# A change to a kernel

A Trainium2 kernel in raw Bass. Each change is traced through the code before it is run; then its result is given, and at the end why.

## The inputs

From the reference program:

~~~python
kernel_name = 'mk_vit_tower_cls_d1_tok_img768_r4_b27b77'
~~~

The reference program's inputs, by name, type and shape:

~~~text
x: float32 [64, 3, 224, 224]
cls_tok: float32 [1, 1, 192]
L0_tok_W_proj: float32 [192, 768]
L0_tok_b_proj: float32 [192]
L0_attn_wq: float32 [4, 192, 192]
L0_attn_wk: float32 [4, 192, 192]
L0_attn_wv: float32 [4, 192, 192]
L0_attn_wo: float32 [4, 192, 192]
L0_attn_w_gate: float32 [192, 768]
L0_attn_w_up: float32 [192, 768]
L0_ffn_gate_w: float32 [192, 4]
L0_ffn_gate_b: float32 [4]
L0_ffn_gate_center: float32 [4]
L0_ffn_w1: float32 [4, 192, 768]
L0_ffn_b1: float32 [4, 768]
L0_ffn_w2: float32 [4, 768, 192]
L0_ffn_b2: float32 [4, 192]
~~~

## The kernel

This version passes the check below. Parts that the changes do not touch are left out, as marked.

~~~python
from contextlib import ExitStack
import concourse.bass as bass
from concourse import mybir
F32 = mybir.dt.float32
F16 = mybir.dt.float16
U32 = mybir.dt.uint32
I32 = mybir.dt.int32
ALU = mybir.AluOpType
ACT = mybir.ActivationFunctionType
AX_X = mybir.AxisListType.X
IMGS = 64
PAIR = 2
STEPS = IMGS // PAIR
TOK = 197
TP = PAIR * TOK
D = 192
KB = 96
DB = D // KB
PATCH = 768
PKT = PATCH // 128
Z_BLOCKS = ((0, 128), (128, D - 128))
E = 4
HD = 16
G = E * D // KB
HG = KB // HD
HU = HG // 2
HP = HG // 2
QKP = E * D // 128
OB = E * D // 128
TERMS = ((0, 0), (1, 0), (1, 1), (2, 1), (3, 2), (4, 2), (4, 3), (5, 3))
KS, QS = 3, 2
VW = 2 * HD + 1
WIN = 64
# ... lines 34 to 47 stand in the diff
MASK_ID = 16384.0
LN_EPS = 1e-5
TOKENS = IMGS * TOK
# ... lines 51 to 54 left out
CAP = TOKENS + TS
# ... lines 56 to 60 left out
TPP = TP + 128 - ROWS[1]
W1N, W2N = 2 * 2 * HID, 2 * HM * D
WREC = W1N + W2N
def tile_of(tt):
# ... lines 65 to 71 stand in the diff
              masks, before, ids0, fill, table, out):
    rec_d = nc.dram_tensor("rec_d", (REC_ROWS, REC), F32, kind="Internal").ap()
    wx_d = nc.dram_tensor("wx_d", (E, 128, WREC), F16, kind="Internal").ap()
    bx_d = nc.dram_tensor("bx_d", (E, 2, D), F16, kind="Internal").ap()
    with ExitStack() as ctx:
        def sb(name, shape, dt=F32):
            return ctx.enter_context(nc.sbuf_tensor(name, shape, dt))
        attention = ExitStack()
        def sb1(name, shape, dt=F32):
            return attention.enter_context(nc.sbuf_tensor(name, shape, dt))
        def sem(name):
            return ctx.enter_context(nc.semaphore(name))
        ident_s = sb("ident_s", [128, 128])
# ... lines 85 to 89 left out
        wqkv_s = sb1("wqkv_s", [128, 2, 3, 2, E * D], F16)
        wgu_s = sb1("wgu_s", [128, 2, OB, 2 * D], F16)
        w1_s = sb1("w1_s", [128, 2, 2, E, HID], F16)
        w2_s = sb1("w2_s", [128, 2, E, HM, D], F16)
        gate_s = sb1("gate_s", [128, 2, 2, E], F16)
        b2_s = sb1("b2_s", [E, 2, D], F16)
        tok_bias_s = sb1("tok_bias_s", [128, 2, D])
# ... lines 97 to 103 stand in the diff
        z = sb1("z", [128, 4, D])
        rec = sb1("rec", [128, 4, REC])
        h, z2 = rec[:, :, 0:D], rec[:, :, D:IDC]
        rec_id = rec[:].bitcast(U32)[:, :, IDC]
        zt1 = sb1("zt1", [128, 3, TP], F16)
        zt2 = sb1("zt2", [128, 3, TPP], F16)
# ... lines 110 to 114 left out
        qt_f = sb1("qt_f", [128, 2 * QKP * TP], F16)
        kt_f = sb1("kt_f", [128, max(2 * QKP * TP, 2 * G * 2 * D)], F16)
        stacks_f = sb1("stacks_f", [128, (KS * HG + QS * HP) * TP], F16)
        v_f = sb1("v_f", [128, PAIR * 3 * E * 12 * VW], F16)
        qt = qt_f[:].rearrange("p (g s t) -> p g s t", s=2, g=QKP)
        kt = kt_f[:, 0:2 * QKP * TP].rearrange("p (g s t) -> p g s t", s=2, g=QKP)
        kst = stacks_f[:, 0:KS * HG * TP].rearrange("p (b h t) -> p b h t", b=KS, h=HG)
# ... lines 122 to 139 stand in the diff
        o_e = w2_s[:].rearrange("p s e m d -> p (s e m d)").bitcast(F32)[:, 0:2 * 4 * 2 * D].rearrange(
            "p (b t d) -> p b t d", b=2, t=4)
        lg = sb1("lg", [128, 4, E])
        top = sb1("top", [128, 4, 1])
        onehot = sb1("onehot", [128, 4, E], F16)
# ... lines 145 to 151 left out
        x_raw = sb1("x_raw", [128, PKT, TP])[:]
        bank = [ctx.enter_context(nc.psum_tensor(f"bank{n}", [128, 512], F32)) for n in range(8)]
        const_in = sem("const_in")
        stage_in = sem("stage_in")
        x_in = sem("x_in")
        y_out = sem("y_out")
        split_hi = sem("split_hi")
        split_lo = sem("split_lo")
        merge_mm = sem("merge_mm")
# ... lines 161 to 167 stand in the diff
        nums = sorted(s.num for s in S.values())
        assert nums == list(range(nums[0], nums[0] + len(nums)))
        per_turn = range(nums[0], nums[-1] + 1)
# ... lines 171 to 193 left out
        def product(psum, passes):
            for n, (stat, mov) in enumerate(passes):
                mm = nc.tensor.matmul(psum, stat, mov, start=(n == 0), stop=(n == len(passes) - 1))
            return mm
        PATCH_BANK, PATCH_PARTS = 7, 6
# ... lines 199 to 205 stand in the diff
            return bank[PROJ_BANK[n]][:, 0:2 * D if proj[n][0] == "v" else TP]
        def proj_target(n, part):
            kind, j = proj[n]
            if kind == "v":
                half, img, _, _ = tile_of(j // 2)
                return v[:, img, 2 * half, 24 * (j % 2):24 * (j % 2) + 24, part * HD:part * HD + HD]
            return (kt if kind == "k" else qt)[:, j, part, :]
# ... lines 213 to 217 left out
        def project_in(pe, n):
            kind, j = proj[n]
            if kind == "v":
                _, _, c0, _ = tile_of(j // 2)
# ... lines 222 to 228 left out
            product(proj_psum(n), passes).then_inc(S["proj_mm"], 1)
        def project_hi(act, n, first=0):
            act.wait_ge(S["proj_mm"], n - first + 1)
            nc.scalar.activation(proj_target(n, 0), proj_src(n), ACT.Copy, scale=proj_scale(n)
                                 ).then_inc(S["proj_hi"], 1)
        def project_lo(dve, n, first=0):
            dve.wait_ge(S["proj_hi"], n - first + 1)
            nc.vector.scalar_tensor_tensor(out=proj_target(n, 1), in0=proj_src(n), scalar=proj_scale(n),
                                           in1=proj_target(n, 0), op0=ALU.mult, op1=ALU.subtract
                                           ).then_inc(S["proj_lo"], 1)
        def stack_queries(sp, g, done):
            j0, p = place_of(g)
            for b in range(3):
                sp.dma_start(qst[32 * b:32 * b + 32, g % QS], qt[32 * p:32 * p + 32, j0:j0 + HP, (0, 0, 1)[b]]
                             ).then_inc(S[done], 16)
        def stack_keys(sp, g, done):
            j0, p = place_of(g)
            for b in range(3):
                for a in range(2):
                    r0, k0 = 32 * b + HD * a, 32 * p + HD * a
                    sp.dma_start(kst[r0:r0 + HD, g % KS, a:HG:2], kt[k0:k0 + HD, j0:j0 + HP, (0, 1, 0)[b]]
                                 ).then_inc(S[done], 16)
        def patch_part(pe, n):
            tt, part = divmod(n, PATCH_PARTS)
            _, _, c0, rows = tile_of(tt)
# ... lines 254 to 258 left out
            for p in range(size * part, size * part + size):
                mm = nc.tensor.matmul(patch_psum(tt), *passes[p], start=(p == 0), stop=(p == len(passes) - 1))
            if part == PATCH_PARTS - 1:
                mm.then_inc(S["patch_mm"], 1)
        def turn(pe, z, ready, b, blk, done):
            f0, fn = Z_BLOCKS[blk]
            for tt in range(4):
                _, _, c0, rows = tile_of(tt)
                if blk == 0:
                    pe.wait_ge(S[ready], tt + 1)
                mm = nc.tensor.transpose(bank[b][0:fn, c0:c0 + rows], z[0:rows, tt, f0:f0 + fn],
                                         ident_s[0:rows, 0:rows])
            mm.then_inc(S[done], 1)
        def high_of(act, b, blk, target, done, his):
            fn = Z_BLOCKS[blk][1]
            act.wait_ge(S[done], blk + 1)
            nc.scalar.copy(target[0:fn, 2 * blk, 0:TP], bank[b][0:fn, 0:TP]).then_inc(S[his], 1)
# ... lines 276 to 288 left out
        def moments(chain, src, tt):
            half, img, _, rows = tile_of(tt)
# ... lines 291 to 301 left out
        def normalise(dve, times, src, z, ready, tt):
            half, _, _, rows = tile_of(tt)
# ... lines 304 to 312 left out
        def logits(b):
            for tt in range(4):
                c0 = tile_of(tt)[2]
                mm = product(bank[b][:, E * tt:E * tt + E],
# ... lines 317 to 371 left out
        with nc.Block() as block:
            @block.sync
            def _(sp):
# ... lines 375 to 401 left out
            def _(act):
# ... lines 403 to 413 left out
            def _(dve):
                for n, (stage, c0, cols, rows, _, target, scale, _) in enumerate(splits):
                    dve.wait_ge(split_hi, n + 1)
                    nc.vector.scalar_tensor_tensor(out=target(1), in0=stage[0:rows, c0:c0 + cols],
                                                   scalar=scale, in1=target(0), op0=ALU.mult,
                                                   op1=ALU.subtract).then_inc(split_lo, 1)
                for g in range(OB):
                    dve.wait_ge(split_hi, len(splits) + g + 1)
                    nc.vector.scalar_tensor_tensor(out=wgu_s[:, 1, g, :], in0=bank[g][:, 0:2 * D],
                                                   scalar=WSCALE, in1=wgu_s[:, 0, g, :], op0=ALU.mult,
                                                   op1=ALU.subtract).then_inc(split_lo, 1)
                dve.wait_ge(split_hi, len(splits) + OB + 1)
                nc.vector.tensor_tensor(x_s[:, 1], x_raw, x_s[:, 0], ALU.subtract).then_inc(split_lo, 1)
# ... lines 427 to 432 left out
            def _(pe):
                pe.wait_ge(const_in, 16 * 2)
                for g in range(OB):
                    parts = [(m, e, k) for m, (b, e) in enumerate(TERMS) if b == g for k in range(DB)]
                    for n, (m, e, k) in enumerate(parts):
                        mm = nc.tensor.matmul(bank[g][:, 0:2 * D], wo_raw[:, k, m, :], wgu_raw[:, e * DB + k, :],
                                              start=(n == 0), stop=(n == len(parts) - 1))
                    mm.then_inc(merge_mm, 1)
        with nc.Block() as block:
            @block.sync
            def _(sp):
                sp.dma_start(x_raw, x_t[1]).then_inc(x_in, 16)
                sp.wait_ge(wx_out, 16 * (3 * E + 2))
                sp.wait_ge(S["dve_zeroed"], 1)
                sp.wait_ge(S["proj_lo"], 2 * HP)
                stack_queries(sp, 0, "stacked_next")
                stack_keys(sp, 0, "stacked_next")
                sp.wait_ge(S["stacked_next"], 16 * 9)
            @block.tensor
            def _(pe):
# ... lines 453 to 457 left out
                for n in range(NV, len(proj)):
                    before = [m for m in range(NV, n) if PROJ_BANK[m] == PROJ_BANK[n]]
                    if before:
                        pe.wait_ge(S["proj_lo"], before[-1] - NV + 1)
                    project_in(pe, n)
            @block.scalar
            def _(act):
# ... lines 465 to 468 left out
                act.wait_ge(x_in, 32)
# ... lines 470 to 472 left out
            def _(pool):
                inverse_std(pool, 0)
            @block.vector
            def _(dve):
                nc.vector.memset(stacks_f[:], 0.0).then_inc(S["dve_zeroed"], 1)
# ... lines 478 to 487 left out
                    low_of(dve, 4 + blk, blk, zt1, "z1t_hi", "z1t_lo")
                for n in range(NV, len(proj)):
                    project_lo(dve, n, NV)
# ... lines 491 to 500 stand in the diff
        SR, TR = 3, 3
        T_BANK, O_BANK, OT_BANK = SR, SR + TR, 7
        GU_BANKS = [u % SR for u in range(UNITS - SR, UNITS)] + [T_BANK] * (SR == 3)
# ... lines 504 to 520 stand in the diff
        Z2_MOMENTS, Z2_NORMS = {1: 0, 2: 1, 3: 2, 4: 3}, {6: (0, 1), 7: (2, 3)}
# ... lines 522 to 537 stand in the diff
            if 0 <= n < half:
                return range(n, n + PATCH_RATE)
            n -= PATCH_RATE * PATCH_GAP
            return range(n, n + PATCH_RATE) if half <= n < 2 * half else ()
        def ot_bank(e, blk):
            return bank[O_BANK if (e, blk) == (1, 1) else OT_BANK]
        with nc.Fori(0, STEPS, hint_back_edge=True) as i:
            with nc.Block(no_gpsimd_drain=True) as block:
                @block.sync
# ... lines 547 to 566 stand in the diff
                    stack_keys(sp, 0, "stacked_next")
                    sp.wait_ge(S["stacked_next"], 16 * 9)
# ... lines 569 to 635 stand in the diff
                        for tt in range(4):
                            _, _, c0, rows = tile_of(tt)
                            mm = nc.tensor.transpose(ot_bank(e, blk)[:, c0:c0 + rows],
                                                     o_e[0:rows, e, tt, 128 * blk:128 * blk + 128],
                                                     ident_s[0:rows, 0:rows])
                        mm.then_inc(S["ot_mm"], 1)
                    def gate_up(tt, b):
                        _, _, c0, rows = tile_of(tt)
                        for s, zi in ((0, 0), (0, 1), (1, 0)):
                            mm = nc.tensor.matmul(bank[GU_BANKS[tt]][0:rows, 0:2 * D], ot[:, b, zi, c0:c0 + rows],
# ... lines 646 to 648 left out
                    def gate_first(tt):
                        if tt == 0:
                            pe.wait_ge(S["ot_lo"], 3)
                        if tt < SR:
                            pe.wait_ge(S["p_ready"], UNITS - SR + tt + 1)
                        else:
                            pe.wait_ge(S["pt_lo"], UNITS)
                        for b in range(OB // 2):
                            gate_up(tt, b)
                    def project_next(n):
                        before = [m for m in range(NV, n) if PROJ_BANK[m] == PROJ_BANK[n]]
                        if n == NV:
                            pe.wait_ge(S["z1t_lo"], 2)
                        if before:
                            pe.wait_ge(S["proj_lo"], before[-1] + 1)
# ... lines 664 to 670 stand in the diff
                            scores(s)
                        for n in V_STEPS.get(s, ()):
                            before = [m for m in range(n) if PROJ_BANK[m] == PROJ_BANK[n]]
                            if before:
                                pe.wait_ge(S["proj_lo"], before[-1] + 1)
                            project_in(pe, n)
                        if s in Z2_TURNS:
                            if Z2_TURNS[s] == 0:
                                pe.wait_ge(S["proj_lo"], NV)
# ... lines 680 to 687 left out
                        for n in patch_at(s):
                            if n == 0:
                                pe.wait_ge(S["pos_read"], 1)
                                pe.wait_ge(S["x_lo"], 1)
# ... lines 692 to 721 left out
                    for tt in range(4):
                        for b in range(OB // 2, OB):
                            if tt == 0:
                                pe.wait_ge(S["ot_lo"], b + 1)
                            mm = gate_up(tt, b)
                        mm.then_inc(S["gu_mm"], 1)
# ... lines 728 to 732 left out
                def _(act):
                    def ot_high(e, blk):
                        act.wait_ge(S["ot_mm"], 3 * e + blk + 1)
                        nc.scalar.copy(ot[:, 3 * e + blk, 0, :], ot_bank(e, blk)[:, 0:TP]).then_inc(S["ot_hi"], 1)
                    def squash(tt):
                        rows = tile_of(tt)[3]
                        act.wait_ge(S["gu_mm"], tt + 1)
                        nc.scalar.activation(sig[0:rows, tt, :], bank[GU_BANKS[tt]][0:rows, 0:D], ACT.Tanh,
                                             scale=0.5 * INV).then_inc(S["sig_ready"], 1)
# ... lines 742 to 760 stand in the diff
                            ins.then_inc(S["p_ready"], 1)
                        for n in V_STEPS.get(s, ()):
                            project_hi(act, n)
                        if s - OT_HI in Z2_TURNS:
                            high_of(act, OT_BANK, Z2_TURNS[s - OT_HI], zt2, "z2t_mm", "z2t_hi")
                        if s - OT_HI in OT_STEPS:
# ... lines 767 to 769 left out
                    def cast_x(k):
                        if k == 0:
                            act.wait_ge(S["patch_mm"], 4)
                            act.wait_ge(x_in, 16 * i + 48)
                        nc.scalar.copy(x_s[:, 0, k], x_raw[:, k])
                    for g in range(G - 3, G):
                        act.wait_ge(S[f"stacked{g % 3}"], stacks_done(g))
# ... lines 777 to 790 left out
                def _(pool):
                    def divide(w):
# ... lines 793 to 796 left out
                        pool.wait_ge(S["o_copied"], w + 1)
                        nc.gpsimd.tensor_tensor(mine, o_raw[0:rows, w % 2, :, :, 0:HD],
                                                o_raw[0:rows, w % 2, :, :, HD:2 * HD],
                                                ALU.add).then_inc(S["o_summed"], 1)
                        pool.wait_ge(S["o_summed"], w + 1)
                        pool.wait_ge(S["o_rcp_ready"], w + 1)
# ... lines 803 to 815 stand in the diff
                @block.vector
                def _(dve):
# ... lines 818 to 824 stand in the diff
                    def invert_o(w):
                        rows = ROWS[w % 2]
                        dve.wait_ge(S["o_copied"], w + 1)
# ... lines 828 to 831 left out
                    def ot_low(e, blk):
                        dve.wait_ge(S["ot_hi"], 3 * e + blk + 1)
                        nc.vector.tensor_tensor(ot[:, 3 * e + blk, 1, :], ot_bank(e, blk)[:, 0:TP],
                                                ot[:, 3 * e + blk, 0, :], ALU.subtract).then_inc(S["ot_lo"], 1)
# ... lines 836 to 847 left out
                        nc.vector.tensor_tensor(h[0:rows, tt, :], h_in[0:rows, tt, :], gu, ALU.add)
                    for s in range(UNITS + LAG_LO):
                        w = window_at(s, LAG_OC)
# ... lines 851 to 879 stand in the diff
                        if s in Z2_MOMENTS:
                            moments(chain, h, Z2_MOMENTS[s])
                        for tt in Z2_NORMS.get(s, ()):
# ... lines 883 to 893 left out
                        done = [n for n in patch_at(s - PATCH_LAG) if (n + 1) % (2 * PATCH_PARTS) == 0]
# ... lines 895 to 924 left out
        with nc.Block() as block:
            @block.sync
            def _(sp):
                sp.wait_ge(wx_out, 16 * (3 * E + 2))
            @block.tensor
            def _(pe):
# ... lines 931 to 936 left out
            def _(act):
                act.wait_ge(x_in, 16 * (STEPS + 2))
# ... lines 939 to 941 left out
            def _(pool):
                inverse_std(pool, 0)
                scatter(pool)
                pool.wait_ge(scat, 64 * (STEPS + 1))
            @block.vector
            def _(dve):
# ... lines 948 to 1008 left out
        Z_BANK, H_BANK, HB, F_BANK = 0, 2, 3, 5
        def w1_of(j, s, blk, m):
            c0 = (2 * s + blk) * HID + 128 * m
            return wx_t[:, j % WS, c0:c0 + 128]
        def w2_of(j, s, m):
            c0 = W1N + (HM * s + m) * D
# ... lines 1015 to 1017 left out
        with nc.Block() as block:
            @block.sync
            def _(sp):
# ... lines 1021 to 1026 left out
                for j in range(NT):
                    r, w = j % RS, j % WS
                    row = sp.value_load(plan_i[0:1, j:j + 1], min_val=0, max_val=E * CAP)
# ... lines 1030 to 1043 left out
            def _(pe):
                def turn_tile(j):
# ... lines 1046 to 1048 left out
                    for blk in range(2):
                        for k in range(TK):
                            f0, fn = Z_BLOCKS[blk]
                            mm = nc.tensor.transpose(bank[Z_BANK + blk][0:fn, 128 * k:128 * k + 128],
# ... lines 1053 to 1085 left out
            def _(act):
# ... lines 1087 to 1105 left out
            def _(pool):
# ... lines 1107 to 1117 left out
            def _(dve):
                def zt_low(j):
                    dve.wait_ge(T["zt_hi"], 2 * j + 1)
                    nc.vector.tensor_tensor(zt_t[:, j % ZS, 1, :], bank[Z_BANK][:, 0:TS], zt_t[:, j % ZS, 0, :],
                                            ALU.subtract).then_inc(T["zt_lo"], 1)
                    dve.wait_ge(T["zt_hi"], 2 * j + 2)
                    nc.vector.tensor_tensor(zt_t[64:128, j % ZS, 2, :], bank[Z_BANK + 1][0:64, 0:TS],
                                            zt_t[0:64, j % ZS, 2, :], ALU.subtract).then_inc(T["zt_lo"], 1)
# ... lines 1126 to 1135 left out
                for j in range(NT):
                    for m in range(HM):
# ... lines 1138 to 1143 left out
                        nc.vector.tensor_tensor(ht[:, j % 2, 1, m, :], gel[:, a % GS, :], ht[:, j % 2, 0, m, :],
                                                ALU.subtract).then_inc(T["ht_lo"], 1)
# ... lines 1146 to 1150 left out
def layouts(x, cls_tok, L0_tok_W_proj, L0_tok_b_proj, L0_attn_wq, L0_attn_wk, L0_attn_wv, L0_attn_wo,
# ... lines 1152 to 1160 left out
    x_t = np.zeros((STEPS, 128, PKT, PAIR, TOK), f)
# ... lines 1162 to 1169 left out
    for g in range(G):
        j0, row = place_of(g)
        order[j0:j0 + HP, row] = HP * g + np.arange(HP)
    columns = (2 * HD * order.reshape(-1, 1) + np.arange(2 * HD)).reshape(-1)
    wq, wk, wv = (w.transpose(2, 0, 1).reshape(D, E * D) for w in (L0_attn_wq, L0_attn_wk, L0_attn_wv))
    wqkv = np.stack([packed(w) for w in (wq[:, columns], wk[:, columns], wv)], 1)
    wgu = np.concatenate([L0_attn_w_gate.T, L0_attn_w_up.T], 1)
    wo = np.zeros((D, 2 * E, 128), f)
    for m, (b, e) in enumerate(TERMS):
# ... lines 1179 to 1189 stand in the diff
    fill[:, REC:] = CAP * np.arange(E)
    c = np.ascontiguousarray
    return dict(
        x_t=x_t.reshape(STEPS, 128, PKT, TP),
# ... lines 1194 to 1206 left out
        masks=np.concatenate(masks, 1).astype(np.float16),
        before=np.stack([np.triu(np.ones((128, 128)), 1), np.ones((128, 128))], 1).astype(np.float16),
# ... lines 1209 to 1225 left out
~~~

## The check

Each version is built for the chip and then run in the instruction-level simulator with its race detector on. The run must end, and the outputs must be finite and agree with the reference within bounds. A version can fail by a data race, a semaphore race, a deadlock, NaN or inf, wrong values, a read of memory that it has not written, or a refusal by the build. The simulator fills memory that was never written with NaN and refuses most reads of bytes that still belong to an earlier tile.

## Change 1, to the kernel above

~~~diff
--- before.py
+++ after.py
@@ -34,14 +34,18 @@
 HID = 768
 HM = HID // 128
 ROWS = (128, TOK - 128)
-QW = (0, 128)
-EDGE = 4
-KW0 = (0, TOK - 128 - EDGE)
-KWN = (128, 128 + EDGE)
-EDGE_STEP = EDGE
-PTN = (HU * 128, HU * (TOK - 128) + EDGE)
-PT2 = (HU + 1) * (TOK - 128)
-UNITS = G * 8
+REST = TOK - 3 * WIN
+UQ = (0, 128 + REST, 128)
+UK = (0, TOK - 128, 129 - WIN)
+UKN = (128, 128, 128 + REST - UK[2])
+RM = 65
+UROWS = (128, 128, RM)
+UHEADS = (HU, HU, 1)
+LATE = WIN + REST
+RQ = HG * PAIR
+ZQ = 3 * WIN + REST + WIN
+PER = 7
+UNITS = G * PER
 WSCALE = 256.0
 INV = 1.0 / WSCALE
 MASKED = 61440.0
@@ -65,7 +69,8 @@
     half, img = tt // 2, tt % 2
     return half, img, TOK * img + 128 * half, ROWS[half]
 def unit_of(u):
-    return u // 8, u // 4 % 2, u // 2 % 2, u % 2
+    g, r = divmod(u, PER)
+    return g, 0 if r < 4 else 1 if r < 6 else 2, r // 2 % 2, r % 2
 def place_of(g):
     return HP * (g // 4), g % 4
 def vit_layer(nc, x_t, wp, tok_bias, wqkv, wo, wgu, gate_w, gate_bc, w1, b1, w2, b2, ident, mask_id,
@@ -97,7 +102,7 @@
         gate_bc_s = sb1("gate_bc_s", [128, 2, E])
         rank_s = sb1("rank_s", [128, E])
         mask_id_s = sb1("mask_id_s", [128, 128], F16)
-        masks_s = sb1("masks_s", [128, HU * sum(KWN)], F16)
+        masks_s = sb1("masks_s", [128, sum(h * n for h, n in zip(UHEADS, UKN))], F16)
         x_s = sb1("x_s", [128, 2, PKT, TP], F16)
         h_next = sb1("h_next", [128, 4, D])
         h_in = sb1("h_in", [128, 4, D])
@@ -122,18 +127,19 @@
         qst = stacks_f[:, KS * HG * TP:].rearrange("p (b h t) -> p b h t", b=QS, h=HP)
         v = v_f[:].rearrange("p (i n h c) -> p i n h c", i=PAIR, n=3, h=E * 12)
         XR, PR = 3, 4
-        OT_AT = PR * 2 * PT2 + XR * 256
-        p_s = sb1("p_s", [128, XR * HU * KWN[1]])
+        p_s = sb1("p_s", [128, XR * HU * 128])
         sig = p_s[:, 0:4 * D].rearrange("p (t d) -> p t d", t=4)
         smin = sb1("smin", [128, XR, HU])
-        pt_f = sb1("pt_f", [128, PR * 2 * HU * KWN[1]], F16)
+        pt_f = sb1("pt_f", [128, PR * 2 * HU * 128], F16)
         pt = pt_f[:].rearrange("p (r s n) -> p r s n", r=PR, s=2)
-        pt_late = w1_s[:].rearrange("p s b e n -> p (s b e n)")[:, 0:PR * 2 * PT2].rearrange(
-            "p (r s n) -> p r s n", r=PR, s=2)
-        edges = w1_s[:].rearrange("p s b e n -> p (s b e n)")[:, PR * 2 * PT2:PR * 2 * PT2 + XR * 256].bitcast(
-            F32).rearrange("p (r n) -> p r n", r=XR)
-        ot = w1_s[:].rearrange("p s b e n -> p (s b e n)")[:, OT_AT:OT_AT + 2 * OB * TP].rearrange(
-            "p (b c t) -> p b c t", b=OB, c=2)
+        freed = w1_s[:].rearrange("p s b e n -> p (s b e n)")
+        freed2 = w2_s[:].rearrange("p s e m d -> p (s e m d)")
+        PL_N, OT_N, QZ_N, RT_N = PR * 2 * HG * LATE, 2 * OB * TP, QS * HP * PAIR * ZQ, 2 * RQ * LATE
+        pt_late = freed[:, 0:PL_N].rearrange("p (r s h q) -> p r s h q", r=PR, s=2, h=HG)
+        ot = freed[:, PL_N:PL_N + OT_N].rearrange("p (b c t) -> p b c t", b=OB, c=2)
+        q_zeros = freed[:, PL_N + OT_N:PL_N + OT_N + QZ_N].rearrange("p (b h i n) -> p b h i n", b=QS, h=HP, i=PAIR)
+        OE_N = 2 * 2 * 4 * 2 * D
+        pt_rest = freed2[:, OE_N:OE_N + RT_N].rearrange("p (s h q) -> p s h q", s=2, h=RQ)
         gated = pt_f[:, 0:8 * D].bitcast(F32).rearrange("p (t d) -> p t d", t=4)
         o_raw = sb1("o_raw", [128, 2, PAIR, HG, VW])
         o_rcp = sb1("o_rcp", [128, 2, PAIR, HG, 1])
@@ -161,7 +167,7 @@
         scat = sem("scat")
         wx_out = sem("wx_out")
         names = """patch_mm embedded z1_ready z2_ready z1t_mm z1t_hi z1t_lo z2t_mm z2t_hi z2t_lo var_ready rstd_ready
-            dve_zeroed proj_mm proj_hi proj_lo v_dup stacked_next stacked0 stacked1 stacked2 scores_mm min_ready p_ready edge_ready pt_mm pt_hi pt_lo pv_mm
+            dve_zeroed proj_mm proj_hi proj_lo v_dup q_spread stacked_next stacked0 stacked1 stacked2 scores_mm min_ready p_ready pt_mm pt_hi pt_lo pv_mm
             o_copied o_summed o_rcp_ready o_ready ot_mm ot_hi ot_lo gu_mm sig_ready dve_own h_moved
             tail_ready lg_mm lg_read onehot_ready pos_mm pos_read pos_ready x_lo""".split()
         S = {n: sem(n) for n in names}
@@ -199,7 +205,7 @@
         def patch_psum(tt):
             return bank[PATCH_BANK][0:tile_of(tt)[3], D * (tt % 2):D * (tt % 2) + D]
         qk = [(kind, j) for j in range(QKP) for kind in ("k", "q")]
-        proj = [("v", j) for j in (0, 2, 1, 3, 4, 6, 5, 7)] + qk
+        proj = [("v", j) for j in (0, 2, 4, 6, 1, 3, 5, 7)] + qk
         NV = 8
         PROJ_BANK = [3, 4, 5, 6, 7, 6, 7, 7] + [4, 5, 4, 5, 4, 5, 6, 4, 5, 6, 4, 5]
         def proj_psum(n):
@@ -491,10 +497,10 @@
                 nc.vector.memset(zt2[:], 0.0)
                 nc.vector.memset(rec[:], 0.0)
                 nc.vector.memset(early[:], FAR)
-                nc.vector.memset(v[:, :, 1], 0.0)
                 dve.wait_ge(wx_out, 16 * (3 * E + 2))
                 nc.vector.memset(pt_late, 0.0)
-                nc.vector.memset(edges, 0.0)
+                nc.vector.memset(q_zeros, 0.0)
+                nc.vector.memset(pt_rest, 0.0)
         nc.all_engine_barrier(sems_to_clear=per_turn)
         def stacks_done(g):
             return 16 * sum(9 if m > 0 else 0 for m in range(g % 3, g + 1, 3))
@@ -504,17 +510,24 @@
         def o_bank(rows):
             return bank[O_BANK][0:rows, 0:PAIR * HG * VW].rearrange("p (i h c) -> p i h c", i=PAIR, h=HG)
         def p_slot(u):
-            c0 = u % XR * HU * KWN[1]
-            return p_s[0:ROWS[unit_of(u)[1]], c0:c0 + HU * KWN[unit_of(u)[1]]]
+            kind = unit_of(u)[1]
+            c0 = u % XR * HU * 128
+            return p_s[0:UROWS[kind], c0:c0 + UHEADS[kind] * UKN[kind]]
+        def turned_probs(u):
+            kind, t = unit_of(u)[1], bank[T_BANK + u % TR]
+            if kind == 0:
+                return t[:, 0:HU * 128]
+            if kind == 1:
+                return t[:, 0:HG * WIN].rearrange("p (h q) -> p h q", h=HG)
+            return t[0:UKN[2], 0:RQ * REST].rearrange("p (h q) -> p h q", h=RQ)
         def probs(u, hl):
-            return pt_late[:, u % PR, hl] if unit_of(u)[1] else pt[:, u % PR, hl, 0:PTN[0]]
-        def turned_probs(u):
-            return bank[T_BANK + u % TR][:, 0:PTN[unit_of(u)[1]]]
-        def edge_of(u):
-            return u // 8 * 4 + u % 4
-        def split_heads(ap):
-            return ap.rearrange("p (h k) -> p h k", h=HU)
-        LAG_EDGE, LAG_T, LAG_HI, LAG_LO, LAG_PV = 1, 2, 3, 4, 5
+            kind = unit_of(u)[1]
+            if kind == 0:
+                return pt[:, u % PR, hl]
+            return pt_late[:, u % PR, hl, :, REST:LATE] if kind == 1 else pt_rest[0:UKN[2], hl, :, 0:REST]
+        def split_heads(ap, kind):
+            return ap.rearrange("p (h k) -> p h k", h=UHEADS[kind])
+        LAG_T, LAG_HI, LAG_LO, LAG_PV = 2, 3, 4, 5
         LAG_OC, LAG_OR = 6, 7
         LAG_V = 1
         V_STEPS = {0: (0, 1), 1: (2, 3), 2: (4,), 3: (5,), 4: (6,), 6: (7,)}
@@ -522,16 +535,18 @@
         Z2_TURNS = {9: 0, 12: 1}
         AT_LOGITS, AT_WEIGH, AT_CHOOSE, AT_COUNT, AT_PLACE, AT_RANK = 15, 16, 17, 19, 20, 21
         PATCH_STEP, PATCH_GAP, PATCH_LAG, PATCH_RATE = 22, 2, 1, 2
-        OT_STEPS = {41: 0, 44: 1, 47: 2}
+        OT_STEPS = {38: 0, 41: 1, 44: 2}
         OT_HI, OT_LO = 1, 2
-        Z1_MOMENTS, Z1_NORMS, Z1_TURNS = {40: 0, 42: 1, 44: 2, 46: 3}, {49: (0, 1), 50: (2, 3)}, {52: 0, 56: 1}
-        GU_STEPS = {65: 0}
+        Z1_MOMENTS, Z1_NORMS, Z1_TURNS = {37: 0, 39: 1, 41: 2, 43: 3}, {46: (0, 1), 47: (2, 3)}, {48: 0, 52: 1}
+        GU_STEPS = {57: 0}
         GATE_PROJ = (range(NV + 3, NV + 4), range(NV + 4, NV + 6), range(NV + 6, NV + 7), range(NV + 7, NV + 8))
         GATE_CAST = (range(0, 1), range(1, 3), range(3, 4), range(4, 6))
         PIPE = UNITS + LAG_PV
         def window_at(s, lag):
             u = s - lag
-            return u // 4 if 0 <= u < UNITS and u % 4 == 3 else None
+            return {3: 2 * (u // PER), 6: 2 * (u // PER) + 1}.get(u % PER) if 0 <= u < UNITS else None
+        def window_end(w):
+            return PER * (w // 2) + (PER if w % 2 else 4)
         def patch_at(s):
             half = 2 * PATCH_PARTS
             n = PATCH_RATE * (s - PATCH_STEP)
@@ -547,20 +562,25 @@
                 def _(sp):
                     stack_queries(sp, 1, "stacked1")
                     stack_keys(sp, 1, "stacked1")
+                    def copy_values(heads):
+                        k0, n0 = UK[2], 128 - UK[2]
+                        sp.dma_start(v[0:n0, :, 1, heads], v[k0:128, :, 0, heads]).then_inc(S["v_dup"], 16)
+                        sp.dma_start(v[n0:UKN[2], :, 1, heads], v[128 - UK[1]:128 - UK[1] + REST, :, 2, heads]
+                                     ).then_inc(S["v_dup"], 16)
                     sp.wait_ge(S["proj_lo"], 4)
-                    for j in range(HU):
-                        for img in range(PAIR):
-                            sp.dma_start(v[EDGE_STEP * j:EDGE_STEP * j + EDGE, img, 1, j::HU],
-                                         v[KW0[1]:KW0[1] + EDGE, img, 0, j::HU]).then_inc(S["v_dup"], 16)
+                    copy_values(slice(0, 24))
                     stack_keys(sp, 2, "stacked2")
-                    sp.wait_ge(S["x_lo"], 1)
-                    sp.dma_start(x_raw, x_t[(i + 2) % STEPS]).then_inc(x_in, 16)
+                    sp.wait_ge(S["proj_lo"], NV)
+                    copy_values(slice(24, 48))
                     for g in range(2, G):
-                        sp.wait_ge(S["scores_mm"], 8 * (g - QS + 1))
+                        sp.wait_ge(S["scores_mm"], PER * (g - QS + 1))
                         stack_queries(sp, g, f"stacked{g % 3}")
                         if g + 1 < G:
-                            sp.wait_ge(S["scores_mm"], 8 * (g + 1 - KS + 1))
+                            sp.wait_ge(S["scores_mm"], PER * (g + 1 - KS + 1))
                             stack_keys(sp, g + 1, f"stacked{(g + 1) % 3}")
+                        if g == 3:
+                            sp.wait_ge(S["x_lo"], 1)
+                            sp.dma_start(x_raw, x_t[(i + 2) % STEPS]).then_inc(x_in, 16)
                     sp.wait_ge(S["proj_lo"], NV + 2 * HP)
                     sp.wait_ge(S["scores_mm"], UNITS)
                     stack_queries(sp, 0, "stacked_next")
@@ -569,67 +589,83 @@
                 @block.tensor
                 def _(pe):
                     def scores(u):
-                        g, half, hh, img = unit_of(u)
-                        q0, rows = TOK * img + QW[half], ROWS[half]
-                        k0, kn = TOK * img + KW0[half], KWN[half]
-                        if u % 8 == 0 and g > 0:
+                        g, kind, hh, img = unit_of(u)
+                        rows, n = UROWS[kind], UHEADS[kind] * UKN[kind]
+                        if u % PER == 0 and g > 0:
                             pe.wait_ge(S[f"stacked{g % 3}"], stacks_done(g))
+                        if u % PER == 4:
+                            pe.wait_ge(S["q_spread"], 2 * g + 2)
                         if u >= SR:
                             pe.wait_ge(S["p_ready"], u - SR + 1)
-                        ps = bank[u % SR][0:rows, 0:HU * kn]
-                        m0 = half * HU * KWN[0]
-                        nc.tensor.matmul(ps, mask_id_s[:, 0:rows], masks_s[:, m0:m0 + HU * kn],
-                                         start=True, stop=False)
-                        for two, j0, j1 in ((0, 0, 2), (1, 2, 3)) if hh == 0 else ((1, 0, 1), (2, 1, 3)):
-                            h0 = HU * hh
-                            mm = nc.tensor.matmul(ps[:, j0 * kn:j1 * kn], qst[:, g % QS, two, q0:q0 + rows],
-                                                  kst[:, g % KS, h0 + j0:h0 + j1, k0:k0 + kn],
-                                                  start=False, stop=(j1 == HU))
+                        ps = bank[u % SR][0:rows, 0:n]
+                        m0 = sum(UHEADS[k] * UKN[k] for k in range(kind))
+                        nc.tensor.matmul(ps, mask_id_s[:, 0:rows], masks_s[:, m0:m0 + n], start=True, stop=False)
+                        if kind == 2:
+                            for c in range(RQ):
+                                h, img = divmod(c, PAIR)
+                                k0, z0 = TOK * img + UK[2], 3 * WIN - REST * c
+                                mm = nc.tensor.matmul(ps, q_zeros[:, g % QS, h // 2, img, z0:z0 + RM],
+                                                      kst[:, g % KS, h, k0:k0 + UKN[2]],
+                                                      start=False, stop=(c == RQ - 1))
+                        else:
+                            q0, k0 = TOK * img + UQ[kind], TOK * img + UK[kind]
+                            for half in ((hh,), (0, 1))[kind]:
+                                for two, j0, j1 in ((0, 0, 2), (1, 2, 3)) if half == 0 else ((1, 0, 1), (2, 1, 3)):
+                                    h0 = HU * half
+                                    queries = (qst[:, g % QS, two, q0:q0 + 128] if kind == 0 else
+                                               q_zeros[:, g % QS, two, img, (1 - half) * WIN:(1 - half) * WIN + 128])
+                                    mm = nc.tensor.matmul(ps[:, j0 * 128:j1 * 128], queries,
+                                                          kst[:, g % KS, h0 + j0:h0 + j1, k0:k0 + 128],
+                                                          start=False, stop=(j1 == HU and half == (hh, 1)[kind]))
                         mm.then_inc(S["scores_mm"], 1)
                     def turn_p(u):
-                        _, half, _, _ = unit_of(u)
-                        rows, kn = ROWS[half], KWN[half]
+                        kind = unit_of(u)[1]
+                        rows, kn = UROWS[kind], UKN[kind]
                         turned = bank[T_BANK + u % TR]
                         pe.wait_ge(S["p_ready"], u + 1)
                         if u >= TR:
                             pe.wait_ge(S["pt_lo"], u - TR + 1)
                         else:
                             pe.wait_ge(S["proj_lo"], PROJ_BANK.index(T_BANK + u) + 1)
-                        if half:
-                            pe.wait_ge(S["edge_ready"], edge_of(u) + 1)
-                            nc.tensor.transpose(turned[:, HU * rows:HU * rows + rows], edges[0:rows, u % XR],
-                                                ident_s[0:rows, 0:rows])
-                        for j in range(HU):
-                            k0 = j * kn + kn - 128
-                            mm = nc.tensor.transpose(turned[:, j * rows:j * rows + rows],
-                                                     p_slot(u)[:, k0:k0 + 128], ident_s[0:rows, 0:rows])
+                        for j in range(UHEADS[kind]):
+                            mm = nc.tensor.transpose(turned[0:kn, j * rows:j * rows + rows],
+                                                     p_slot(u)[:, j * kn:j * kn + kn], ident_s[0:rows, 0:rows])
                         mm.then_inc(S["pt_mm"], 1)
                     def times_v(u):
-                        g, half, hh, img = unit_of(u)
-                        w = u // 4
-                        rows = ROWS[half]
+                        g, kind, hh, img = unit_of(u)
                         pe.wait_ge(S["pt_lo"], u + 1)
                         if u == 0:
                             pe.wait_ge(S["proj_lo"], 6)
                         if u == UNITS // 2:
                             pe.wait_ge(S["proj_lo"], NV)
-                        if u == 4:
-                            pe.wait_ge(S["v_dup"], 16 * PAIR * HU)
-                        if u % 4 == 0 and w >= 1:
-                            pe.wait_ge(S["o_copied"], w)
-                        h0 = HG * g + HU * hh
-                        o = o_bank(rows)[:, img, HU * hh:HU * hh + HU, :]
-                        if half:
-                            nc.tensor.matmul(o, probs(u, 0)[:, HU * rows:PT2], v[:, img, 1, h0:h0 + HU, :],
-                                             start=True, stop=False)
-                        for j in range(HU):
-                            for hl in range(2):
-                                mm = nc.tensor.matmul(o[:, j], probs(u, hl)[:, j * rows:j * rows + rows],
-                                                      v[:, img, 2 * half, h0 + j, :],
-                                                      start=(hl == 0 and not half), stop=(hl == 1 and not half))
-                        if half:
-                            mm = nc.tensor.matmul(o, probs(u, 1)[:, HU * rows:PT2], v[:, img, 1, h0:h0 + HU, :],
-                                                  start=False, stop=True)
+                        if kind == 2:
+                            pe.wait_ge(S["v_dup"], 32 * (g // 4 + 1))
+                        if u % PER in (0, 4):
+                            w = 2 * g + (u % PER == 4)
+                            if w >= 1:
+                                pe.wait_ge(S["o_copied"], w)
+                        if kind == 0:
+                            o = o_bank(128)[:, img]
+                            for j in range(HU):
+                                h = HU * hh + j
+                                for hl in range(2):
+                                    mm = nc.tensor.matmul(o[:, h], probs(u, hl)[:, j * 128:j * 128 + 128],
+                                                          v[:, img, 0, HG * g + h, :], start=(hl == 0), stop=(hl == 1))
+                        elif kind == 1:
+                            o = o_bank(LATE)[:, img]
+                            for m in range(HG):
+                                h = HU * (m % 2) + m // 2
+                                for hl in range(2):
+                                    mm = nc.tensor.matmul(o[:, h], pt_late[:, u % PR, hl, m], v[:, img, 2, HG * g + h, :],
+                                                          start=(hl == 0), stop=(hl == 1))
+                        else:
+                            for c in range(RQ):
+                                h, img = divmod(c, PAIR)
+                                o = o_bank(LATE)[:, img]
+                                for hl in range(2):
+                                    mm = nc.tensor.matmul(o[:, h], pt_rest[0:UKN[2], hl, c],
+                                                          v[0:UKN[2], img, 1, HG * g + h, :], start=False, stop=(hl == 1),
+                                                          skip_group_check=True)
                         mm.then_inc(S["pv_mm"], 1)
                     def turn_o(e, blk):
                         pe.wait_ge(S["o_ready"], G * e + G)
@@ -664,7 +700,7 @@
                         elif PROJ_BANK[n] == O_BANK:
                             pe.wait_ge(S["ot_lo"], 5)
                         else:
-                            pe.wait_ge(S["pt_lo"], UNITS - (T_BANK + TR - 1 - PROJ_BANK[n]) - 1)
+                            pe.wait_ge(S["pt_lo"], 1 + max(u for u in range(UNITS) if T_BANK + u % TR == PROJ_BANK[n]))
                         project_in(pe, n)
                     for s in range(PIPE):
                         if s < UNITS:
@@ -742,19 +778,17 @@
                     for s in range(UNITS + LAG_HI):
                         u = s - LAG_HI
                         if 0 <= u < UNITS:
-                            half = unit_of(u)[1]
                             act.wait_ge(S["pt_mm"], u + 1)
                             if u >= PR:
                                 act.wait_ge(S["pv_mm"], u - PR + 1)
-                            nc.scalar.copy(probs(u, 0)[:, 0:PTN[half]], turned_probs(u)
-                                           ).then_inc(S["pt_hi"], 1)
+                            nc.scalar.copy(probs(u, 0), turned_probs(u)).then_inc(S["pt_hi"], 1)
                         if s < UNITS:
-                            half = unit_of(s)[1]
-                            rows, kn = ROWS[half], KWN[half]
+                            kind = unit_of(s)[1]
+                            rows, kn = UROWS[kind], UKN[kind]
                             act.wait_ge(S["min_ready"], s + 1)
                             if s >= XR:
                                 act.wait_ge(S["pt_mm"], s - XR + 1)
-                            for j in range(HU):
+                            for j in range(UHEADS[kind]):
                                 ins = nc.scalar.activation(
                                     p_slot(s)[:, j * kn:j * kn + kn], bank[s % SR][0:rows, j * kn:j * kn + kn],
                                     ACT.Exp, scale=-1.0, bias=smin[0:rows, s % XR, j:j + 1])
@@ -803,13 +837,27 @@
                         rcp = o_rcp[0:rows, w % 2]
                         nc.gpsimd.tensor_tensor(mine, mine, rcp.broadcast_to([rows, PAIR, HG, HD]),
                                                 ALU.mult).then_inc(S["o_ready"], 1)
-                    nc.gpsimd.tensor_tensor(x_s[:, 1], x_raw, x_s[:, 0], ALU.subtract).then_inc(S["x_lo"], 1)
+                    def spread_queries(g):
+                        q = qst[0:96, g % QS].rearrange("p h (i t) -> p h i t", i=PAIR)
+                        if g > 0:
+                            pool.wait_ge(S[f"stacked{g % 3}"], stacks_done(g))
+                        if g >= QS:
+                            pool.wait_ge(S["scores_mm"], PER * (g - QS + 1))
+                        nc.gpsimd.tensor_copy(q_zeros[0:96, g % QS, :, :, WIN:2 * WIN], q[:, :, :, UQ[1]:TOK]
+                                              ).then_inc(S["q_spread"], 1)
+                        nc.gpsimd.tensor_copy(q_zeros[0:96, g % QS, :, :, 3 * WIN:3 * WIN + REST],
+                                              q[:, :, :, UQ[2]:UQ[2] + REST]).then_inc(S["q_spread"], 1)
+                    spread_queries(0)
                     inverse_std(pool, 0)
                     nc.gpsimd.tensor_copy(h_in[:, 0:2], h_next[:, 0:2])
                     nc.gpsimd.tensor_copy(h_in[0:ROWS[1], 2:4], h_next[0:ROWS[1], 2:4]).then_inc(S["h_moved"], 1)
+                    spread_queries(1)
+                    nc.gpsimd.tensor_tensor(x_s[:, 1], x_raw, x_s[:, 0], ALU.subtract).then_inc(S["x_lo"], 1)
                     for w in range(2 * G):
                         divide(w)
-                        if w == 2:
+                        if w % 2 == 1 and w // 2 + 2 < G:
+                            spread_queries(w // 2 + 2)
+                        if w == 3:
                             scatter(pool)
                         if w == 9:
                             inverse_std(pool, 1)
@@ -818,7 +866,7 @@
                     chain = Chain(dve)
                     def take_o(w):
                         rows = ROWS[w % 2]
-                        dve.wait_ge(S["pv_mm"], 4 * w + 4)
+                        dve.wait_ge(S["pv_mm"], window_end(w))
                         if w >= 2:
                             dve.wait_ge(S["o_ready"], w - 1)
                         nc.vector.tensor_copy(o_raw[0:rows, w % 2], o_bank(rows)).then_inc(S["o_copied"], 1)
@@ -851,29 +899,19 @@
                         if w is not None:
                             take_o(w)
                         if s < UNITS:
-                            half = unit_of(s)[1]
-                            rows, kn = ROWS[half], KWN[half]
-                            ps = split_heads(bank[s % SR][0:rows, 0:HU * kn])
-                            least = smin[0:rows, s % XR, :]
+                            kind = unit_of(s)[1]
+                            rows, n = UROWS[kind], UHEADS[kind] * UKN[kind]
+                            ps = split_heads(bank[s % SR][0:rows, 0:n], kind)
+                            least = smin[0:rows, s % XR, 0:UHEADS[kind]]
                             dve.wait_ge(S["scores_mm"], s + 1)
                             nc.vector.tensor_reduce(least, ps, AX_X, ALU.min).then_inc(S["min_ready"], 1)
                         for n in V_STEPS.get(s - LAG_V, ()):
                             project_lo(dve, n)
                         u = s - LAG_LO
                         if 0 <= u < UNITS:
-                            half = unit_of(u)[1]
                             dve.wait_ge(S["pt_hi"], u + 1)
-                            nc.vector.tensor_tensor(probs(u, 1)[:, 0:PTN[half]], turned_probs(u),
-                                                    probs(u, 0)[:, 0:PTN[half]], ALU.subtract
+                            nc.vector.tensor_tensor(probs(u, 1), turned_probs(u), probs(u, 0), ALU.subtract
                                                     ).then_inc(S["pt_lo"], 1)
-                        u = s - LAG_EDGE
-                        if 0 <= u < UNITS and unit_of(u)[1]:
-                            dve.wait_ge(S["p_ready"], u + 1)
-                            if u >= XR:
-                                dve.wait_ge(S["pt_mm"], u - XR + 1)
-                            nc.vector.tensor_copy(edges[0:EDGE, u % XR, 0:HU * EDGE],
-                                                  split_heads(p_slot(u)[0:EDGE])[:, :, 0:EDGE]
-                                                  ).then_inc(S["edge_ready"], 1)
                         w = window_at(s, LAG_OR)
                         if w is not None:
                             invert_o(w)
@@ -1179,11 +1217,13 @@
         i0, i1 = max(128 * b, D * e), min(128 * b + 128, D * e + D)
         wo[:, m, i0 - 128 * b:i1 - 128 * b] = L0_attn_wo[e][:, i0 - D * e:i1 - D * e]
     masks = []
-    for half in range(2):
-        q = QW[half] + np.arange(128)[:, None]
-        k = KW0[half] + np.arange(KWN[half])[None, :]
+    row = np.arange(128)[:, None]
+    for q, k0, kn, heads in ((row, UK[0], UKN[0], HU), (UQ[1] + row % WIN, UK[1], UKN[1], HU),
+                             (UQ[2] + row % REST, UK[2], UKN[2], 1)):
+        k = k0 + np.arange(kn)[None, :]
         m = np.where((q - k >= 0) & (q - k < WIN), 0.0, MASKED)
-        masks.append(np.tile(m, (1, HU)))
+        masks.append(np.tile(m, (1, heads)))
+    masks[2][RQ * REST:] = 0.0
     ids0 = np.stack([tile_of(tt)[2] + np.arange(128) for tt in range(4)], 1) - TP
     fill = np.zeros((128, REC + E), f)
     fill[:, IDC] = np.array([FAR_ID], np.uint32).view(f)[0]
~~~

### Trace

1. The hunks in order.
- Constants: REST=5, UQ=(0,133,128), UK=(0,69,65), UKN=(128,128,68), RM=65, LATE=69, RQ=12, ZQ=261, PER=7, UNITS=56.
- `unit_of`: per group, r=0..3 is kind 0, r=4,5 kind 1 (img 0,1), r=6 kind 2.
- `masks_s`: 836 columns.
- `p_s`, `pt_f` shrink; `pt_late`, `ot`, `q_zeros` lie in `w1_s`, `pt_rest` in `w2_s`.
- Semaphores: `q_spread` added, `edge_ready` removed. `proj` order changed.
- Prologue memsets; probability views; step tables; `window_at`, `window_end`.
- SP: `copy_values`, the later `x_raw` load, waits in units of 7.
- PE: `scores`, `turn_p`, `times_v`, one proj wait. ACT, Pool and DVE follow. Host masks.

2. Space and aliasing. PL_N=4·2·6·69=3312, OT_N=4728, QZ_N=2·3·2·261=3132: 11172 of the 12288 in `w1_s`. `o_e` covers 6144 fp16 of `w2_s`; RT_N=1656 ends at 7800 of 9216. Are these bytes still being copied to `wx_d`? `dve.wait_ge(wx_out, 16 * (3 * E + 2))` precedes the three memsets. Closed.

3. Scores. Kind 1, half 0 takes q_zeros columns 64..191: data in rows 0..63, zeros after. Half 1 takes 0..127: data in rows 64..127. Kind 2, c=0 starts at 192, c=11 at 137 and ends at 202; data 192..196 lands in rows 5c..5c+4, and the kind 1 data at 64..127 is not reached. The mask uses `UQ[2] + row % REST`, which agrees. Keys 65..132 cover the windows of queries 128..132, and 69..196 those of 133..196. Rows 60..64 have zero queries and `masks[2][RQ * REST:] = 0.0`. The mask matmul alone has `start=True`, over all n columns, so the rest accumulate. Correct.

4. `q_spread`. Does group 0 block? Pool calls `spread_queries(0)` first and without a wait; PE at u=4 waits for 2. For g=2, Pool waits for `scores_mm` 7, after `divide(1)`, which needs DVE step 13; PE needs the copy at u=18. For g=7 the copy follows `divide(11)`, DVE step 48, and PE needs it at u=53. No cycle. The stack DMA for g=2 overwrites qst slot 0 only after `scores_mm` 7, hence after units 4 and 6, which waited for the spread that reads the slot. Closed.

5. v copies. New order 0,2,4,6 finishes heads 0..23 of all four tiles at `proj_lo` 4; `NV` finishes 24..47. Rows 0..62 are keys 65..127, and v block 2 rows 59..63 (keys 128..132) go to rows 63..67. Only `v[0:UKN[2], ...]` is read, so the dropped memset is not missed.

6. Is the `v_dup` wait exact? `pe.wait_ge(S["v_dup"], 32 * (g // 4 + 1))` asks 32 for the first pair of DMAs. SP issues the second pair after `proj_lo` 8 (V_STEPS ends at step 6), with no wait on `v_dup`; PE's wait stands at step 11. The Trainium skill's DMA page says engines finish independently and that two DMAs in flight sharing one semaphore can meet an early threshold with mixed increments. So 32 can be met while a piece of the first pair is outstanding. The stack DMAs avoid this by three semaphores, together with SP's `scores_mm` waits before one is used again. This fault is possible, depending on overlap: the first pair has several steps' head start.

7. Probabilities. Kind 1 transposes put column j·128+64·half+q, viewed as m=2j+half; `h = HU * (m % 2) + m // 2` recovers the head. Kind 2 gives [68, 12, 5]. ACT and DVE shapes agree. `pt_rest` has one buffer, used every 7 units; ACT waits for `pv_mm` u−3, past the previous use. Closed.

8. The O bank for the late window. Units 4 and 5 write `o[:, h]` for 6 heads × 2 images, 33 columns each, in one bank (396 of 512 fp32), rows 0..68:
`start=(hl == 0), stop=(hl == 1)`.
Unit 6 then adds to all twelve areas with `start=False ... skip_group_check=True`. Are the written-bits still set there?
The PSUM page says that a `first_mm` matmul clears the bits, not the data, of the whole 2 KiB bank over the quadrants it writes. Rows 0..68 are quadrants 0..2 each time.
By hand: img 0, m=0 (h=0): hl=0 clears the bank and sets columns 0..32; hl=1 adds. m=1 (h=3): its hl=0 clears the bank again, so h=0's bits go. This repeats through img 1, m=5 (h=5). After unit 5 only image 1, head 5 has its bits set.

9. Unit 6. c=0 is h=0, img 0: bits clear, so hl=0 overwrites all 69 rows; hl=1 adds onto that. The stationary operand `pt_rest[0:UKN[2], hl, c]` has 69 columns, of which only 0:REST are ever written; 5..68 remain zero from the memset. Rows 5..68 therefore become exactly 0, including the denominator column 32. The result of kind 1 is lost for eleven of the twelve areas. Only c=11 accumulates as intended. `skip_group_check` quiets a group check; it does not restore bits. Nothing between units 5 and 6 sets them.
The old code opened and closed each group serially, with the wide matmul carrying the start, so it never resumed a closed group.

10. What follows. DVE copies the bank to `o_raw` at window 1 (`pv_mm` 7). `invert_o` fills `o_rcp`; its body is left out, but with a sole denominator column of 33 it must invert column 32, which is 0 for rows 5..68, giving inf. Pool sums 0+0 and multiplies by `rcp`: 0·inf is NaN. This happens in the first trip, group 0, on any schedule.

11. Remaining places. `window_at` gives u%7=3 and 6; `window_end` gives 4, 7, 11, 14. PE waits for `o_copied` 2g+1 at times_v(7g+4), step 7g+9, and DVE's take_o(2g) at its step 7g+9 needs pv_mm 7g+4 from PE step 7g+8. `GU_BANKS` becomes 2,0,1,3, waited by p_ready 54..56 and pt_lo 56. The `x_raw` reload waits for `x_lo`, which Pool posts before any divide. No fault.

12. Weighing. The bank-wide bit clearing is certain: every late window loses its sums, zero denominators turn into inf, then NaN. The shared `v_dup` count is a possible semaphore race, met about as early but only by overlap. The forecast is a NaN or inf failure, with the semaphore race the next candidate.

Verdict before the run: it produces NaN or inf (chance of passing: 20 in 100).

### Result

The version failed with a semaphore race.

~~~text
SemaphoreRace: PE (I-863) waits for semaphore $125 v_dup >= 32, which can be met by SP (I-547) (incremented it to 16), SP (I-548) (incremented it to 32) and also by SP (I-556) (incremented it to 48), SP (I-557) (incremented it to 64): on hardware the wait may pass after either.
~~~

## Trying a fix

Step 6 found this: I-547 and I-548 are the first `copy_values` pair, I-556 and I-557 the second, and I-863 the wait for 32. SP must wait for 32 before issuing the second pair, ordering its increments after those counted. Step 8's separate PSUM fault is mended too.

~~~diff
--- before.py
+++ after.py
@@ -572,4 +572,5 @@
                     stack_keys(sp, 2, "stacked2")
                     sp.wait_ge(S["proj_lo"], NV)
+                    sp.wait_ge(S["v_dup"], 32)
                     copy_values(slice(24, 48))
                     for g in range(2, G):
@@ -653,18 +654,17 @@
                                                           v[:, img, 0, HG * g + h, :], start=(hl == 0), stop=(hl == 1))
                         elif kind == 1:
-                            o = o_bank(LATE)[:, img]
-                            for m in range(HG):
-                                h = HU * (m % 2) + m // 2
-                                for hl in range(2):
-                                    mm = nc.tensor.matmul(o[:, h], pt_late[:, u % PR, hl, m], v[:, img, 2, HG * g + h, :],
-                                                          start=(hl == 0), stop=(hl == 1))
+                            return
                         else:
                             for c in range(RQ):
                                 h, img = divmod(c, PAIR)
-                                o = o_bank(LATE)[:, img]
+                                o, m = o_bank(LATE)[:, img], 2 * (h % HU) + h // HU
+                                for hl in range(2):
+                                    nc.tensor.matmul(o[:, h], pt_late[:, (u - 2 + img) % PR, hl, m],
+                                                     v[:, img, 2, HG * g + h, :], start=(hl == 0), stop=False)
                                 for hl in range(2):
                                     mm = nc.tensor.matmul(o[:, h], pt_rest[0:UKN[2], hl, c],
-                                                          v[0:UKN[2], img, 1, HG * g + h, :], start=False, stop=(hl == 1),
-                                                          skip_group_check=True)
+                                                          v[0:UKN[2], img, 1, HG * g + h, :], start=False, stop=(hl == 1))
+                                if RQ - 3 <= c < RQ - 1:
+                                    mm.then_inc(S["pv_mm"], 1)
                         mm.then_inc(S["pv_mm"], 1)
                     def turn_o(e, blk):
~~~

The SP wait orders the second pair after the counted increments. Each late area now sums its four products in one unbroken group at unit 6, so no cleared bit is relied on. `pv_mm` still gains seven per group; counts 7g+5 and 7g+6 come later, but only kind 0 copies into `pt` wait for them. `pt_late` slots are rewritten from unit 7g+11, after count 7g+8. Left-out waits on `pv_mm` are the remaining risk. Chance of passing: 80 in 100.

The patched version passed the check.

The run confirms that the patched version passes the check; it was not run on a chip. The SP wait cures the race. It was not the only way, as "must" above suggests: a separate semaphore for the second pair, or a PE wait for all 64, would also remove the race. It gives up the overlap between the two `copy_values` pairs, and SP's later stacking DMAs wait behind the first pair too. The PSUM rewrite moves the kind 1 products from units 4 and 5 to unit 6. No run tested it alone, so neither its need nor the NaN of step 10 is shown by a run.

## Why change 1 failed

Where a wait counts DMAs' increments, an increment that it does not count must be ordered after that wait or after the counted increments. The earlier kernel's 16 * PAIR * HU = 96 was the total of its six DMAs.

On a chip, the Trainium skill's DMA page says, HWDGE writes the unused 16 − k increments at once. If 63 and 5 are the slowest dims carried, k is 9 and 5: two pairs post 36 without data, so 32 could pass early (not run).

The trace in hindsight. Step 6 found the fault, but its close wrongly made it depend on overlap; step 12 then ranked it wrongly. Ranking it lower because it is met "only by overlap" assumed that the DMAs' head start mattered. The checker asks whether any order excludes the second pair, and step 6 had already established that no wait did.

"Met about as early" also hid an order. In `times_v(6)` the `v_dup` wait stands before the unit 6 matmuls, and the zero denominators that step 9 predicts would arise only in those matmuls, with NaN later still, after `take_o`, `invert_o` and `divide`.

Steps 8 and 9 rest on the PSUM page's rule that a start clears a whole bank's bits over the quadrants written, and step 10's reciprocal lies in omitted lines. The failing run did not report a NaN, and the patched version replaced those matmuls, so its pass does not show whether the predicted NaN would have followed.

To carry over. When a change splits DMAs into batches that count on one semaphore, check, for every wait below the total, that each increment it does not count is ordered after the wait or after the increments it counts. If one is ordered after neither, treat it as a semaphore race whatever the usual timing, and compare where that wait stands with where any numerical fault first arises.
